# Pacing of the row gathers on the GpSimd queue in the last layer's edge sweep

A Trainium2 kernel in raw Bass, reviewed for correctness before it was run.

## The reference

~~~python
import numpy as np
import jax
import jax.numpy as jnp
def _softmax(x, axis=-1):
    return jax.nn.softmax(x, axis=axis)
def _gelu(x):
    return jax.nn.gelu(x, approximate=True)
def _silu(x):
    return jax.nn.silu(x)
def _sigmoid(x):
    return jax.nn.sigmoid(x)
def _layernorm(x, axis=-1, eps=1e-05):
    m = jnp.mean(x, axis=axis, keepdims=True)
    v = jnp.var(x, axis=axis, keepdims=True)
    return (x - m) / jnp.sqrt(v + eps)
def _scatter_add(tgt, idx, src, axis=0):
    return tgt.at[idx].add(src)
def _segment_sum(src, seg, n):
    return jax.ops.segment_sum(src, seg, n)
kernel_name = 'mk_gnn_preln_d4_gnn_r8_92187a'
def setup_inputs(seed: int=0):
    np.random.seed(seed)
    _w = jnp.asarray
    def _rec_inputs():
        import jax
        import jax.numpy as jnp
        _gk = jax.random.key(seed)
        x = -0.000202 + 1 * jax.random.normal(jax.random.fold_in(_gk, 1), (6250, 64), jnp.float32)
        _s = jax.random.randint(jax.random.fold_in(_gk, 2), (100000,), 0, 6250, jnp.int32)
        _d = jax.random.randint(jax.random.fold_in(_gk, 3), (100000,), 0, 6250, jnp.int32)
        _loop = jnp.arange(6250, dtype=jnp.int32)
        src = jnp.concatenate([_s, _d, _loop])
        dst = jnp.concatenate([_d, _s, _loop])
        _o = jnp.argsort(dst, stable=True)
        src = src[_o]
        dst = dst[_o]
        edge_attr_48 = 5.93493e-05 + 1.00006 * jax.random.normal(jax.random.fold_in(_gk, 12), (206250, 48), jnp.float32)
        edge_type_3 = jax.random.randint(jax.random.fold_in(_gk, 14), (206250,), 0, 3, jnp.int32)
        return (x, src, dst, edge_attr_48, edge_type_3)
    x, src, dst, edge_attr_48, edge_type_3 = _rec_inputs()
    def _L0_gnn_setup():
        import jax, jax.numpy as jnp
        import numpy as np
        N_NODES = 12500
        N_EDGES = 200000
        NODE_IN = 64
        EDGE_OUT = 48
        HIDDEN = 256
        NODE_OUT = 64
        def scatter_mean(src, index, dim_size):
            s = jax.ops.segment_sum(src, index, num_segments=dim_size)
            cnt = jax.ops.segment_sum(jnp.ones((src.shape[0],), src.dtype), index, num_segments=dim_size)
            return s / jnp.maximum(cnt, 1.0)[:, None]
        key = jax.random.key(seed)
        ks = jax.random.split(key, 8)
        x = jax.random.normal(ks[0], (N_NODES, NODE_IN), dtype=jnp.float32)
        edge_index = jax.random.randint(ks[1], (2, N_EDGES), 0, N_NODES, dtype=jnp.int64)
        edge_attr = jax.random.normal(ks[2], (N_EDGES, EDGE_OUT), dtype=jnp.float32)
        u = jax.random.normal(ks[3], (1, 16), dtype=jnp.float32)
        batch = jnp.zeros((N_NODES,), dtype=jnp.int64)
        fan1 = NODE_IN + EDGE_OUT
        W1 = jax.random.uniform(ks[4], (fan1, HIDDEN), minval=-1.0, maxval=1.0) / np.sqrt(fan1)
        b1 = jax.random.uniform(ks[5], (HIDDEN,), minval=-1.0, maxval=1.0) / np.sqrt(fan1)
        W2 = jax.random.uniform(ks[6], (HIDDEN, NODE_OUT), minval=-1.0, maxval=1.0) / np.sqrt(HIDDEN)
        b2 = jax.random.uniform(ks[7], (NODE_OUT,), minval=-1.0, maxval=1.0) / np.sqrt(HIDDEN)
        return {'x': x, 'edge_index': edge_index, 'edge_attr': edge_attr, 'u': u, 'batch': batch, 'W1': W1, 'b1': b1, 'W2': W2, 'b2': b2}
    _L0_gnn_all = _L0_gnn_setup()
    _L0_gnn_in = {k: v for k, v in _L0_gnn_all.items() if k in ('u', 'W1', 'b1', 'W2', 'b2')}
    del _L0_gnn_all
    def _L1_gnn_setup():
        import jax, jax.numpy as jnp
        import numpy as np
        N_NODES = 12500
        key = jax.random.key(seed)
        k1, k2, k3 = jax.random.split(key, 3)
        x = jax.random.normal(k1, (N_NODES, 64), dtype=jnp.float32)
        edge_index = jax.random.randint(k2, (2, 156250), 0, N_NODES, dtype=jnp.int64)
        W = jax.random.normal(k3, (128, 64), dtype=jnp.float32) * (1.0 / np.sqrt(128.0))
        b = jnp.zeros((64,), dtype=jnp.float32)
        return {'x': x, 'edge_index': edge_index, 'W': W, 'b': b}
    _L1_gnn_all = _L1_gnn_setup()
    _L1_gnn_in = {k: v for k, v in _L1_gnn_all.items() if k in ('W', 'b')}
    del _L1_gnn_all
    def _L2_gnn_setup():
        import jax, jax.numpy as jnp
        import numpy as np
        N, E, D, H = (6250, 62500, 64, 8)
        LN_EPS = 1e-05
        SM_EPS = 1e-16
        SLOPE = 0.2
        def layer_norm(x, g, b):
            mu = jnp.mean(x, axis=-1, keepdims=True)
            var = jnp.mean((x - mu) ** 2, axis=-1, keepdims=True)
            return (x - mu) * jax.lax.rsqrt(var + LN_EPS) * g + b
        key = jax.random.key(seed)
        ks = jax.random.split(key, 12)
        glorot = lambda k, shape: jax.random.normal(k, shape, jnp.float32) * np.sqrt(2.0 / (shape[0] + shape[-1]))
        return {'x': jax.random.normal(ks[0], (N, D), jnp.float32), 'edge_index': jax.random.randint(ks[1], (2, E), 0, N, jnp.int64), 'W_att': glorot(ks[2], (D, H * D)), 'att_src': glorot(ks[3], (H, D)), 'att_dst': glorot(ks[4], (H, D)), 'bias_att': jnp.zeros((D,), jnp.float32), 'W1': glorot(ks[5], (D, 2 * D)), 'b1': jnp.zeros((2 * D,), jnp.float32), 'W2': glorot(ks[6], (2 * D, D)), 'b2': jnp.zeros((D,), jnp.float32), 'ln1_g': jnp.ones((D,), jnp.float32), 'ln1_b': jnp.zeros((D,), jnp.float32), 'ln2_g': jnp.ones((D,), jnp.float32), 'ln2_b': jnp.zeros((D,), jnp.float32)}
    _L2_gnn_all = _L2_gnn_setup()
    _L2_gnn_in = {k: v for k, v in _L2_gnn_all.items() if k in ('W_att', 'att_src', 'att_dst', 'bias_att', 'W1', 'b1', 'W2', 'b2', 'ln1_g', 'ln1_b', 'ln2_g', 'ln2_b')}
    del _L2_gnn_all
    def _L3_gnn_setup():
        import jax, jax.numpy as jnp
        import numpy as np
        N_NODES = 12500
        N_EDGES = 125000
        IN_DIM = 64
        OUT_DIM = 64
        NUM_REL = 3
        key = jax.random.key(seed)
        ks = jax.random.split(key, 6)
        x = jax.random.normal(ks[0], (N_NODES, IN_DIM), dtype=jnp.float32)
        edge_index = jax.random.randint(ks[1], (2, N_EDGES), 0, N_NODES, dtype=jnp.int64)
        edge_type = jax.random.randint(ks[2], (N_EDGES,), 0, NUM_REL, dtype=jnp.int64)
        scale = 1.0 / np.sqrt(IN_DIM)
        W_rel = jax.random.uniform(ks[3], (NUM_REL, OUT_DIM, IN_DIM), dtype=jnp.float32, minval=-scale, maxval=scale)
        W_self = jax.random.uniform(ks[4], (OUT_DIM, IN_DIM), dtype=jnp.float32, minval=-scale, maxval=scale)
        b_self = jax.random.uniform(ks[5], (OUT_DIM,), dtype=jnp.float32, minval=-scale, maxval=scale)
        return {'x': x, 'edge_index': edge_index, 'edge_type': edge_type, 'W_rel': W_rel, 'W_self': W_self, 'b_self': b_self}
    _L3_gnn_all = _L3_gnn_setup()
    _L3_gnn_in = {k: v for k, v in _L3_gnn_all.items() if k in ('W_rel', 'W_self', 'b_self')}
    del _L3_gnn_all
    return {'x': x, 'src': src, 'dst': dst, 'edge_attr_48': edge_attr_48, 'edge_type_3': edge_type_3, 'L0_gnn_u': _L0_gnn_in['u'], 'L0_gnn_W1': _L0_gnn_in['W1'], 'L0_gnn_b1': _L0_gnn_in['b1'], 'L0_gnn_W2': _L0_gnn_in['W2'], 'L0_gnn_b2': _L0_gnn_in['b2'], 'L1_gnn_W': _L1_gnn_in['W'], 'L1_gnn_b': _L1_gnn_in['b'], 'L2_gnn_W_att': _L2_gnn_in['W_att'], 'L2_gnn_att_src': _L2_gnn_in['att_src'], 'L2_gnn_att_dst': _L2_gnn_in['att_dst'], 'L2_gnn_bias_att': _L2_gnn_in['bias_att'], 'L2_gnn_W1': _L2_gnn_in['W1'], 'L2_gnn_b1': _L2_gnn_in['b1'], 'L2_gnn_W2': _L2_gnn_in['W2'], 'L2_gnn_b2': _L2_gnn_in['b2'], 'L2_gnn_ln1_g': _L2_gnn_in['ln1_g'], 'L2_gnn_ln1_b': _L2_gnn_in['ln1_b'], 'L2_gnn_ln2_g': _L2_gnn_in['ln2_g'], 'L2_gnn_ln2_b': _L2_gnn_in['ln2_b'], 'L3_gnn_W_rel': _L3_gnn_in['W_rel'], 'L3_gnn_W_self': _L3_gnn_in['W_self'], 'L3_gnn_b_self': _L3_gnn_in['b_self']}
def reference(x, src, dst, edge_attr_48, edge_type_3, L0_gnn_u, L0_gnn_W1, L0_gnn_b1, L0_gnn_W2, L0_gnn_b2, L1_gnn_W, L1_gnn_b, L2_gnn_W_att, L2_gnn_att_src, L2_gnn_att_dst, L2_gnn_bias_att, L2_gnn_W1, L2_gnn_b1, L2_gnn_W2, L2_gnn_b2, L2_gnn_ln1_g, L2_gnn_ln1_b, L2_gnn_ln2_g, L2_gnn_ln2_b, L3_gnn_W_rel, L3_gnn_W_self, L3_gnn_b_self):
    import jax
    import jax.numpy as jnp
    def _L0_gnn_ref(x, edge_index, edge_attr, u, batch, W1, b1, W2, b2):
        import jax, jax.numpy as jnp
        import numpy as np
        N_NODES = 12500
        N_EDGES = 200000
        NODE_IN = 64
        EDGE_OUT = 48
        HIDDEN = 256
        NODE_OUT = 64
        def scatter_mean(src, index, dim_size):
            s = jax.ops.segment_sum(src, index, num_segments=dim_size)
            cnt = jax.ops.segment_sum(jnp.ones((src.shape[0],), src.dtype), index, num_segments=dim_size)
            return s / jnp.maximum(cnt, 1.0)[:, None]
        edge_attr_agg = scatter_mean(edge_attr, edge_index[0], x.shape[0])
        combined = jnp.concatenate([x, edge_attr_agg], axis=1)
        h = jax.nn.relu(combined @ W1 + b1)
        return h @ W2 + b2
    def _L1_gnn_ref(x, edge_index, W, b):
        import jax, jax.numpy as jnp
        import numpy as np
        N_NODES = 12500
        n = x.shape[0]
        row, col = (edge_index[0], edge_index[1])
        neigh = jax.ops.segment_sum(x[row], col, num_segments=n)
        count = jax.ops.segment_sum(jnp.ones_like(col, dtype=x.dtype), col, num_segments=n)
        count = jnp.where(count == 0, jnp.asarray(1.0, x.dtype), count)
        neigh = neigh / count[:, None]
        x_aggr = jnp.concatenate([x, neigh], axis=-1)
        out = x_aggr @ W + b
        return jax.nn.relu(out)
    def _L2_gnn_ref(x, edge_index, W_att, att_src, att_dst, bias_att, W1, b1, W2, b2, ln1_g, ln1_b, ln2_g, ln2_b):
        import jax, jax.numpy as jnp
        import numpy as np
        N, E, D, H = (6250, 62500, 64, 8)
        LN_EPS = 1e-05
        SM_EPS = 1e-16
        SLOPE = 0.2
        def layer_norm(x, g, b):
            mu = jnp.mean(x, axis=-1, keepdims=True)
            var = jnp.mean((x - mu) ** 2, axis=-1, keepdims=True)
            return (x - mu) * jax.lax.rsqrt(var + LN_EPS) * g + b
        n = x.shape[0]
        h = (x @ W_att).reshape(n, H, D)
        a_src = jnp.einsum('nhc,hc->nh', h, att_src)
        a_dst = jnp.einsum('nhc,hc->nh', h, att_dst)
        loops = jnp.arange(n, dtype=edge_index.dtype)
        src = jnp.concatenate([edge_index[0], loops])
        dst = jnp.concatenate([edge_index[1], loops])
        e = a_src[src] + a_dst[dst]
        e = jnp.where(e > 0, e, SLOPE * e)
        m = jax.ops.segment_max(e, dst, num_segments=n)
        e = jnp.exp(e - m[dst])
        s = jax.ops.segment_sum(e, dst, num_segments=n)
        alpha = e / (s[dst] + SM_EPS)
        msg = alpha[:, :, None] * h[src]
        out = jax.ops.segment_sum(msg, dst, num_segments=n)
        att_out = out.mean(axis=1) + bias_att
        x1 = layer_norm(att_out + x, ln1_g, ln1_b)
        ff = jax.nn.relu(x1 @ W1 + b1) @ W2 + b2
        return layer_norm(ff + x1, ln2_g, ln2_b)
    def _L3_gnn_ref(x, edge_index, edge_type, W_rel, W_self, b_self):
        import jax, jax.numpy as jnp
        import numpy as np
        N_NODES = 12500
        N_EDGES = 125000
        IN_DIM = 64
        OUT_DIM = 64
        NUM_REL = 3
        out = x @ W_self.T + b_self
        src = x[edge_index[0]]
        msg = jnp.zeros((src.shape[0], W_rel.shape[1]), dtype=x.dtype)
        for r in range(W_rel.shape[0]):
            msg = msg + jnp.where((edge_type == r)[:, None], src @ W_rel[r].T, 0.0)
        out = out.at[edge_index[1]].add(msg)
        return jax.nn.relu(out)
    edge_index = jnp.stack([src, dst])
    batch0 = jnp.zeros((6250,), jnp.int32)
    h = jnp.maximum(_layernorm(x, axis=-1), 0.0)
    x = x + _L0_gnn_ref(h, edge_index, edge_attr_48, L0_gnn_u, batch0, L0_gnn_W1, L0_gnn_b1, L0_gnn_W2, L0_gnn_b2)
    h = jnp.maximum(_layernorm(x, axis=-1), 0.0)
    x = x + _L1_gnn_ref(h, edge_index, L1_gnn_W, L1_gnn_b)
    h = jnp.maximum(_layernorm(x, axis=-1), 0.0)
    x = x + _L2_gnn_ref(h, edge_index, L2_gnn_W_att, L2_gnn_att_src, L2_gnn_att_dst, L2_gnn_bias_att, L2_gnn_W1, L2_gnn_b1, L2_gnn_W2, L2_gnn_b2, L2_gnn_ln1_g, L2_gnn_ln1_b, L2_gnn_ln2_g, L2_gnn_ln2_b)
    h = jnp.maximum(_layernorm(x, axis=-1), 0.0)
    x = x + _L3_gnn_ref(h, edge_index, edge_type_3, L3_gnn_W_rel, L3_gnn_W_self, L3_gnn_b_self)
    return x
_drawn_inputs = setup_inputs
def setup_inputs(seed=0):
    import zlib
    import numpy as np
    out = dict(_drawn_inputs(seed))
    spreads = {'L1_gnn_b': (0.0, 0.1),
     'L2_gnn_bias_att': (0.0, 0.1),
     'L2_gnn_b1': (0.0, 0.331),
     'L2_gnn_b2': (0.0, 0.1),
     'L2_gnn_ln1_g': (1.0, 0.2),
     'L2_gnn_ln1_b': (0.0, 0.1),
     'L2_gnn_ln2_g': (1.0, 0.2),
     'L2_gnn_ln2_b': (0.0, 0.1)}
    factors = {'edge_attr_48': 3.158,
     'L2_gnn_att_src': 8.0,
     'L2_gnn_att_dst': 8.0,
     'L3_gnn_b_self': 3.989}
    for name, (base, spread) in spreads.items():
        noise = np.random.default_rng([zlib.crc32(name.encode()), seed]).standard_normal(out[name].shape)
        drawn = base * np.exp(spread * noise) if base else spread * noise
        out[name] = jnp.asarray(drawn.astype(out[name].dtype))
    for name, factor in factors.items():
        out[name] = (out[name] * factor).astype(out[name].dtype)
    return out
~~~

## The kernel before

This version passed the check below.

Parts that the change does not touch are left out, as marked.

~~~python
import concourse.bass as bass
from concourse import mybir
from contextlib import ExitStack
f32, i32, bf16 = mybir.dt.float32, mybir.dt.int32, mybir.dt.bfloat16
ALU = mybir.AluOpType
ACT = mybir.ActivationFunctionType
X = mybir.AxisListType.X
P = 128
D = 64
FE = 48
HEADS = 8
HD = HEADS * D
HALF = 26
NACC = 4
JB = 7
BD = 16
GROUP = 4
QUAD = 8
RING = 6
TRING = 16
TSEMS = 4
SUMS0 = 2
GATES = 8
AHEAD = 6
SPLITS = 3
WORDS = SPLITS * HEADS // 2
ROW = D + 1 + WORDS
KEPT = D + 2
BIG = 1e30
BN = 4
HOTS = 4
GP = 12
HS = 18
NZ = HALF - HS
ZB = 10
LN_EPS = 1e-5
# ... lines 37 to 39 left out
class Chain:
    KINDS = ("c", "hw", "sw") + tuple(f"side{n}{t}" for n in range(4) for t in ("", "hw"))
    UNIT = {k: 1 if k == "c" or k[-1].isdigit() else 16 for k in KINDS}
# ... lines 43 to 45 left out
    def prepare(self):
        used = {s[2] for s in self.steps} | ({"c", "pace"} if self.loops else set())
        self.sem = {k: self.ctx.enter_context(self.nc.semaphore(f"{self.name}_{k}")) for k in sorted(used)}
# ... lines 49 to 108 left out
def build(nc, x, src, dst, edge_attr, edge_type, w0a, b0a, w0b, b0b, w1, b1, watt, att_s, att_d, batt, wf1, bf1, wf2,
          bf2, g1, be1, g2, be2, w3, b3, out):
    N, E = x.shape[0], src.shape[0]
    T = -(-E // (P * 2 * HALF)) * 2 * HALF
    EP = P * T
    J = -(-(N + 1) // (P * JB)) * JB
    NP = P * J
    HI = NP // P
    TF = E // P
    REST = E - TF * P
    DUMP = NP
    TAILE = E - (P - 1) * T
    PN, TAILN = N // J, N - N // J * J
    NB = NP // BD
    NQ = -(-(EP // P + NB) // (QUAD * RING)) * RING
    KP = NQ * QUAD
    KW = -(-KP // P)
    TW = -(-T // P)
    TU = -(-T // QUAD)
    NG2 = -(-TU // P)
    BP = NB // 4
    NH = BD * HEADS
    KW4 = -(-(EP // P + NP // BN) // P)
    KP4 = KW4 * P
    HB = HI * BN
    HP = P // 2
    assert TF == T - 1 and 0 < REST < P and 0 < TAILE <= T and HI <= P and PN == P - 1 and 0 < TAILN < J
    def dram(name, shape, dt=f32):
        return nc.dram_tensor(name, shape, dt).ap()
# ... lines 138 to 161 left out
    with top:
        def sb(name, shape, dt=f32, ctx=top):
            return ctx.enter_context(nc.sbuf_tensor(name, shape, dt))
        def sem(name, into=None):
            if into is None:
                return top.enter_context(nc.semaphore(name))
            into.append(nc.alloc_semaphore(name))
# ... lines 169 to 172 left out
        banks = top.enter_context(nc.psum_tensor("banks", [P, 8, 512], f32))
# ... lines 174 to 194 left out
        def normalise(ch, dst_t, src_t, tmp, relu=True, gain=None, shift=None):
            full = [P, J, D]
            s3, q3 = st[:, :].unsqueeze(2), st2[:, :].unsqueeze(2)
            V = "vector"
# ... lines 199 to 331 left out
        V = "vector"
# ... lines 333 to 348 left out
        GROUPS = [(r, min(r + 4, HS)) for r in range(0, HS, 4)]
        NG = len(GROUPS)
        assert NG % 2 and 2 * HS % NACC == 0
        W0 = FE + 1
        ZA = -(-J // ZB)
        ZW = [min(ZB, J - a * ZB) * W0 for a in range(ZA)]
        HAT = ps[ZA - 1][:, 448:448 + HI]
# ... lines 356 to 505 left out
        with ExitStack() as ctx:
# ... lines 507 to 521 left out
            HOTG = [(k * HALF // NG, (k + 1) * HALF // NG) for k in range(NG)]
            assert max(b - a for a, b in HOTG) <= 6
            TT = -(-(T + HALF) // P)
            LOOPS = T // (2 * HALF)
# ... lines 526 to 536 left out
            HH = 2 * LOOPS
# ... lines 538 to 854 left out
        with ExitStack() as ctx:
# ... lines 856 to 867 left out
            V = "vector"
            NCH = J // JB
            PARTS = [(0, 4), (4, JB)]
# ... lines 871 to 1046 left out
        with ExitStack() as ctx:
            NT = 2 * KW4
            HT = HP - GP
            NQD = HT // 4
            MM = 2 * HI
            CHUNK = [m * MM // (NQD - 1) for m in range(NQD)]
# ... lines 1053 to 1073 left out
            NA = 6
# ... lines 1075 to 1392 left out
        UD = 4
        UH = UD * HEADS
        UNITS = [(g, q) for g in range(4) for q in range(BD // UD)]
        NU = len(UNITS)
# ... lines 1397 to 1414 left out
        EARLY = 1
# ... lines 1416 to 1418 left out
        with ExitStack() as ctx:
# ... lines 1420 to 1451 left out
            NL = 2 * KW + NG2
# ... lines 1453 to 1469 left out
            ROWS = [s * HEADS for s in range(SPLITS)] + [SPLITS * HEADS, SPLITS * HEADS + 4]
# ... lines 1471 to 1473 left out
            NCH = J // JB
            PARTS = [(0, 4), (4, JB)]
# ... lines 1476 to 1480 left out
            s_neigh = [sem(f"nodes1_rows{c}", used) for c in range(NCH)]
            (s_w, s_att, s_wlog, s_tr, s_ht, s_asd, s_pk, s_hx, s_const, s_thru, s_rows, s_cnt, s_idx,
             s_f, s_wt, s_out, s_es, s_lf, s_lt, s_lout, s_kl, s_kls, s_fresh, s_sel, s_sf, s_st, s_sc) = (
                sem(f"l2p_{n}", used) for n in (
# ... lines 1485 to 1500 left out
            with nc.Block() as block:
# ... lines 1502 to 1571 left out
                def _(e):
# ... lines 1573 to 1586 left out
                    def turn_pair(c):
                        e.wait_ge(s_mean, c + 1)
                        if c == 0:
                            e.wait_ge(s_copy, 1)
                            e.wait_ge(s_rows, 2)
                        for k, (a, b) in enumerate(PARTS):
                            if c:
# ... lines 1594 to 1730 left out
                def _(e):
# ... lines 1732 to 1735 left out
                    e.wait_ge(s_thru, 2)
                    e.tensor_copy(thru[:, :], ps[0][:, 0:NB]).then_inc(s_rows, 1)
                    e.tensor_copy(tilerow[:, :], ps[1][:, 0:NB]).then_inc(s_rows, 1)
                    e.wait_ge(s_rows, 2)
                    e.wait_ge(s_const, 1)
                    for w in range(KW):
# ... lines 1742 to 1880 left out
        ROUNDS = NQ // RING
        HALFQ = QUAD // GROUP
        W1 = D + 1
        with ExitStack() as ctx:
# ... lines 1885 to 1895 left out
            s_kept = [sem(f"l2_kept_stored{u}") for u in range(RING)]
            (s_there, s_pace, s_pace_sp, s_neq, s_as, s_tag, s_tagc, s_y, s_small, s_wrap, s_exp, s_turn, s_prob, s_sum, s_first, s_half,
             s_begun, s_step, s_run, s_slope) = (sem(f"l2_{n}") for n in (
                "tiles_there", "pace", "pace_of_signals", "node_tags", "logit_tags", "tags_t", "tags_copied", "logits", "small", "wrapped", "exps",
                "exps_t", "prob", "sums", "first_sums", "half_run", "run_begun", "run_step", "run", "slope"))
            SMALL = 9
# ... lines 1902 to 1920 left out
            SMALL_SUM = "clamped from below where it is made, and the blocks and tiles that it counts are given by the shapes"
            flat = gathered[:, :, :, :].rearrange("p g r f -> p (g r f)")
            LIMIT = (TRING * QUAD - 1) * ROW
# ... lines 1924 to 1926 left out
            with nc.Block() as block:
                @block.gpsimd
                def _(e):
                    for g in range(EARLY, TU):
                        if g >= TRING:
                            if g % GATES == 0:
                                gates = loaded(gate[0:1, g:g + GATES], mybir.EngineType.Pool, 1, NQ)
                            e.wait_ge(s_sum, (gates[g % GATES] & 511) + SUMS0)
                            e.sem_inc(s_pace, 1)
                        if g >= TSEMS:
                            e.wait_ge(s_tile[g % TSEMS], 16 * QUAD * (g // TSEMS) + 16)
                            e.sem_inc(s_pace, 1)
                        for r in range(QUAD):
                            gather_tile(e, min(g * QUAD + r, T - 1), gathered[:, g % TRING, r, :], g % TSEMS)
# ... lines 1941 to 2185 left out
        with ExitStack() as ctx:
            GR = 4
# ... lines 2188 to 2202 left out
            N_TYP = 1 + 16 * (len(rows_of(P - 1)) + 1)
# ... lines 2204 to 2326 left out
        with ExitStack() as ctx:
# ... lines 2328 to 2339 left out
            NCH = J // JB
            PARTS = [(0, 4), (4, JB)]
            ROUNDS3 = [(j, min(j + 2, JB)) for j in range(0, JB, 2)]
            NR = len(ROUNDS3)
# ... lines 2344 to 2519 left out
                        if t < NCH:
                            root(s_v1, 2 * t + 2, 0, t, s_r1)
                        if 2 <= t < NCH + 2:
                            root(s_v2, 2 * (t - 2) + 1, 1, t - 2, s_r2)
                        if 1 <= t < NCH + 1:
                            relu(t - 1)
                        if t >= 3:
                            copy_h(t - 3)
                            relations_out(t - 3, 0)
                            relations_out(t - 3, 1)
                        if 2 <= t < NCH + 2:
                            square(s_c3, 3 * (t - 2) + 3, hs, 2, t - 2, s_q3, s_v3, 0)
                        if t >= 3:
                            relations_out(t - 3, 2)
                            relations_out(t - 3, 3)
                @block.tensor
                def _(e):
                    def turn_x1(c):
                        e.wait_ge(s_x1, c + 1)
                        for k, (a, b) in enumerate(PARTS):
                            if c:
                                e.wait_ge(s_xc, 2 * (c - 1) + k + 1)
                            if c > 2:
                                e.wait_ge(s_hc, 2 * (c - 3) + k + 1)
                            for j in range(a, b):
                                last = e.transpose(ps[k][0:D, (j - a) * P:(j - a + 1) * P], x1[:, c * JB + j, :], ident[:, :])
                            last.then_inc(s_xt, 1)
                    def up(c):
                        for k, (a, b) in enumerate(PARTS):
                            e.wait_ge(s_xc, 2 * c + k + 1)
                            if c:
                                e.wait_ge(s_hid, 2 * (c - 1) + k + 1)
                            e.matmul(ps[2 + k][:, 0:(b - a) * P], wf1_s[:, :], xt[:, a * P:b * P], start=True, stop=True)\
                             .then_inc(s_up, 1)
                    def down(c):
                        if c:
                            e.wait_ge(s_c2, 3 * (c - 1) + 1)
                        for k, (a, b) in enumerate(PARTS):
                            e.wait_ge(s_hid, 2 * c + k + 1)
                            for j in range(a, b):
                                last = e.matmul(ps[4][:, j * D:(j + 1) * D], hid[:, j * P:(j + 1) * P], wf2_s[:, :],
                                                start=True, stop=True)
                        last.then_inc(s_down, 1)
                    def turn_h(c):
                        e.wait_ge(s_h, c + 1)
                        for k, (a, b) in enumerate(PARTS):
                            e.wait_ge(s_xc, 2 * min(c + 2, NCH - 1) + k + 1)
                            if c:
                                e.wait_ge(s_hc, 2 * (c - 1) + k + 1)
                            for j in range(a, b):
                                last = e.transpose(ps[k][0:D, (j - a) * P:(j - a + 1) * P], hs[:, c * JB + j, :], ident[:, :])
                            last.then_inc(s_ht, 1)
                    def relate(c, k):
                        a, b = ROUNDS3[k]
                        n = NR * c + k
                        e.wait_ge(s_hc, 2 * c + (1 if b <= PARTS[0][1] else 2))
                        if n > 2:
                            e.wait_ge(s_ev, 2 * (n - 2))
                        for j in range(a, b):
                            last = e.matmul(ps[5 + n % 3][:, (j - a) * 4 * D:(j - a + 1) * 4 * D], ht[:, j * P:(j + 1) * P],
                                            w3_s[:, :], start=True, stop=True)
                        last.then_inc(s_mul, 1)
                    e.wait_ge(s_w3, 32)
                    for t in range(1, NCH + 3):
                        if t < NCH + 1:
                            turn_x1(t - 1)
                            up(t - 1)
                            down(t - 1)
                        if t >= 3:
                            turn_h(t - 3)
                            for k in range(NR):
                                relate(t - 3, k)
        with ExitStack() as ctx:
            ND = 5
            NGA = HALF - ND
            LP = T // (2 * HALF)
            NDT = 2 * LP * ND
            SLOTS = HALF + 1
            NJ = J // JB
            WJ = JB * D
            WR = 3 * D
            PAIRS = [(0, 2), (2, 4), (4, ND)]
            NPR = len(PAIRS)
            NPART = 3
            CB = [(c, min(c + P, NDT)) for c in range(0, NDT, P)]
            g = [sb(f"rows_l3_{h}", [P, HALF, D], f32, ctx) for h in range(2)]
            keep, sums = (sb(n, [P, D, SLOTS], f32, ctx) for n in ("same_by_feature", "sums_by_feature"))
            parts3 = sb("h_parts", [P, NPART, J * D], bf16, ctx)
            w3_s = sb("w3_again", [D, 4 * D], f32, ctx)
            dig = sb("dense_digits", [P, 5, NDT], f32, ctx)
            dig_i = sb("dense_digits_i", [P, NDT], i32, ctx)
            code_t = sb("dense_codes_t", [P, len(CB) * P], f32, ctx)
            rowb = [sb(f"dense_code_rows{h}", [P, ND * P], f32, ctx) for h in range(2)]
            hot = [sb(f"dense_onehot{h}", [P, NJ, ND * P], bf16, ctx) for h in range(2)]
            col = sb("dense_columns", [P, NJ], f32, ctx)
            unit = sb("dense_one", [P, 1], f32, ctx)
            mask_j = sb("dense_mask_j", [P, NDT * JB], f32, ctx)
            mask_r = sb("dense_mask_r", [P, NDT * 3], f32, ctx)
            spare = hs[:, :, :].rearrange("p j f -> p (j f)")
            spent = [0]
            def borrow(n):
                spent[0] += n
                return spare[:, spent[0] - n:spent[0]]
            prod = [borrow(WJ).rearrange("p (j f) -> p j f", f=D) for b in range(2)]
            hrow = borrow(ND * D).rearrange("p (m f) -> p m f", f=D)
            hrow_t = [borrow(2 * P)[0:D, :] for k in range(NPR)]
            prod_r = borrow(2 * WR).rearrange("p (m r f) -> p m r f", r=3, f=D)
            gap = borrow(ND * P).bitcast(bf16).rearrange("p (k a) -> p k a", k=2)
            turned = banks[:, 0:4, :].rearrange("p b c -> p (b c)")[:, 0:D * SLOTS].rearrange("p (f s) -> p f s", f=D)
            l3_sems = []
            s_rows = [sem(f"l3_rows{h}", l3_sems) for h in range(2)]
            s_st = [sem(f"l3_store{h}", l3_sems) for h in range(2)]
            s_code_row = [sem(f"l3_code_rows{h}", l3_sems) for h in range(2)]
            (s_idx, s_pace, s_turned, s_scan, s_back, s_dig, s_parts, s_code, s_codec, s_codest, s_mask, s_w3, s_hot, s_tile,
             s_masked, s_hrow, s_ht, s_htc, s_rel, s_relm, s_dense, s_col, s_gap) = (sem(f"l3_{n}", l3_sems) for n in (
                "staged", "pace", "turned", "scanned", "turned_back", "digits", "parts", "codes_turned", "codes_copied",
                "codes_stored", "masks", "weights", "onehots", "tiles", "tiles_masked", "h_rows", "h_rows_turned",
                "h_rows_t_copied", "relations", "relations_masked", "dense_rows", "columns", "gaps"))
            HOT_RUNS = [(0, 2), (2, 4), (4, 6), (6, NJ)]
            NH = len(HOT_RUNS)
            def count(i, h):
                return i * 2 + h
            def before(i, h, n=1):
                k = h - n
                return i + k // 2, k % 2
            def real(i, h):
                return not isinstance(i, int) or 0 <= 2 * i + h < 2 * LP
            def sweep(turn, after):
                def run_all(e):
                    for h in range(2):
                        turn(e, 0, h)
                    with e.Fori(0, LP - 2) as i:
                        for h in range(2):
                            turn(e, i + 1, h)
                    for h in range(2):
                        turn(e, LP - 1, h)
                    for h in range(after):
                        turn(e, LP, h)
                return run_all
            def bank_t(k):
                return ps[6][0:D, k * 2 * P:(k + 1) * 2 * P] if k < 2 else ps[7][0:D, 2 * WR:2 * WR + P]
            with nc.Block() as block:
                @block.scalar
                def _(e):
                    def stage_index(hh, h):
                        e.copy(idx[h][:, :], src_i[:, bass.ds(hh * HALF, HALF)]).then_inc(s_idx, 1)
                    def onehots(i, h, lo, hi):
                        n = count(i, h)
                        if lo == 0:
                            e.wait_ge(s_code_row[h], i * 16 + 16)
                            if not isinstance(i, int) or i:
                                e.wait_ge(s_tile, (n - 1) * ND)
                        for q in range(lo, hi):
                            a, b = HOT_RUNS[q]
                            if q or not isinstance(n, int) or n:
                                e.wait_ge(s_hot, n * NH + q)
                            for k in range(a, b):
                                last = e.activation(gap[:, k - a, :], rowb[h][:, :], ACT.Square, bias=col[:, k:k + 1])
                            last.then_inc(s_gap, 1)
                            e.wait_ge(s_gap, n * NH + q + 1)
                            e.activation(hot[h][:, a:b, :], gap[:, 0:b - a, :], ACT.Relu, bias=unit[:, 0:1], scale=-1.0)\
                             .then_inc(s_hot, 1)
                    def body(i, h, more):
                        hh = i * 2 + h
                        if more:
                            onehots(i + 1, h, 0, 2)
                        e.wait_ge(s_rows[h], i * 16 * NGA + 16 * NGA)
                        e.wait_ge(s_dense, hh * NPR + NPR)
                        e.wait_ge(s_scan, hh + 1)
                        e.copy(turned[:, :, 0], sums[:, :, HALF])
                        e.copy(turned[:, :, 1:SLOTS], g[h][:, :, :].rearrange("p r f -> p f r"))
                        e.copy(keep[:, :, 1:SLOTS], bc(same[:, bass.ds(hh * HALF, HALF)].unsqueeze(1), [P, D, HALF]))\
                         .then_inc(s_turned, 1)
                        if more:
                            e.wait_ge(s_turned, hh + 1)
                            stage_index(hh + 2, h)
                            onehots(i + 1, h, 2, NH)
                        e.wait_ge(s_scan, hh + 2)
                        e.wait_ge(s_st[h], i * 16 + 16)
                        e.copy(run[h][:, :, :], sums[:, :, 1:SLOTS].rearrange("p f r -> p r f")).then_inc(s_back, 1)
                    e.sem_inc(s_back, 1)
                    for h in range(2):
                        stage_index(h, h)
                    e.wait_ge(s_col, NJ + 1)
                    e.wait_ge(s_parts, 2 * NPART - 1)
                    for h in range(2):
                        onehots(0, h, 0, NH)
                    with e.Fori(0, LP - 1) as i:
                        for h in range(2):
                            body(i, h, True)
                    for h in range(2):
                        body(LP - 1, h, False)
                @block.gpsimd
                def _(e):
                    with e.Fori(0, LP) as i:
                        for h in range(2):
                            hh = i * 2 + h
                            e.wait_ge(s_idx, hh + 1)
                            e.sem_inc(s_pace, 1)
                            for r in range(NGA):
                                e.indirect_dma_start(g[h][:, r, :], None, y3_d,
                                                     bass.IndirectOffsetOnAxis(ap=idx[h][:, r:r + 1], axis=0))\
                                 .then_inc(s_rows[h], 16)
                @block.sync
                def _(e):
                    for h in range(2):
                        e.dma_start(per_edge(run_d)[:, h:h + 1, :], xs[:, 0:1, :]).then_inc(s_st[h], 16)
                    e.dma_start(w3_s[:, :], w3).then_inc(s_w3, 16)
                    e.wait_ge(s_codec, len(CB))
                    for a, b in CB:
                        e.dma_start(srct_d[a * P:b * P].rearrange("(t p) -> t p", p=P), code_t[0:b - a, a:a + P])\
                         .then_inc(s_codest, 16)
                    e.wait_ge(s_codest, 16 * len(CB))
                    def load(i, h):
                        e.dma_start(rowb[h][:, :], srct_d[bass.ds(count(i, h) * ND * P, ND * P)].partition_broadcast(P))\
                         .then_inc(s_code_row[h], 16)
                    def store(i, h):
                        e.wait_ge(s_back, count(i, h) + 2)
                        e.dma_start(per_edge(run_d)[:, bass.ds(count(i, h) * HALF, HALF), :], run[h][:, :, :])\
                         .then_inc(s_st[h], 16)
                    def load_ahead(i, h):
                        e.wait_ge(s_hot, count(i, h) * NH + NH)
                        load(i + 1, h)
                    for h in range(2):
                        load(0, h)
                    for h in range(2):
                        e.wait_ge(s_st[h], 16)
                    load_ahead(0, 0)
                    with e.Fori(0, LP - 2) as i:
                        load_ahead(i, 1)
                        store(i, 0)
                        load_ahead(i + 1, 0)
                        store(i, 1)
                    load_ahead(LP - 2, 1)
                    for i in (LP - 2, LP - 1):
                        for h in range(2):
                            store(i, h)
                    for h in range(2):
                        e.wait_ge(s_st[h], 16 * (LP + 1))
                @block.vector
                def _(e):
                    e.memset(sums[:, :, HALF:SLOTS], 0.0)
                    e.memset(keep[:, :, 0:1], 0.0).then_inc(s_scan, 1)
                    e.sem_inc(s_masked, 2)
                    e.sem_inc(s_hrow, 2)
                    e.sem_inc(s_htc, NPR)
                    def digits():
                        row, typ, p, j1, code = (dig[:, n, :] for n in range(5))
                        e.tensor_copy(row.rearrange("p (h r) -> p h r", r=ND),
                                      src_i[:, :].rearrange("p (h r) -> p h r", r=HALF)[:, :, NGA:HALF]).then_inc(s_dig, 1)
                        e.wait_ge(s_dig, 1)
                        e.tensor_scalar(typ, row, NP - 0.5, None, ALU.is_gt)
                        e.tensor_scalar(p, row, 2 * NP - 0.5, None, ALU.is_gt).then_inc(s_dig, 1)
                        e.wait_ge(s_dig, 2)
                        e.tensor_tensor(typ, typ, p, ALU.add).then_inc(s_dig, 1)
                        e.wait_ge(s_dig, 3)
                        e.scalar_tensor_tensor(row, typ, -float(NP), row, ALU.mult, ALU.add).then_inc(s_dig, 1)
                        e.wait_ge(s_dig, 4)
                        e.tensor_scalar(dig_i[:, :], row, 21400.0, None, ALU.mult).then_inc(s_dig, 1)
                        e.wait_ge(s_dig, 5)
                        e.tensor_scalar(dig_i[:, :], dig_i[:, :], 20, None, ALU.logical_shift_right).then_inc(s_dig, 1)
                        e.wait_ge(s_dig, 6)
                        e.tensor_copy(p, dig_i[:, :]).then_inc(s_dig, 1)
                        e.wait_ge(s_dig, 7)
                        e.scalar_tensor_tensor(row, p, -float(J), row, ALU.mult, ALU.add).then_inc(s_dig, 1)
                        e.wait_ge(s_dig, 8)
                        e.tensor_scalar(dig_i[:, :], row, 9363.0, None, ALU.mult).then_inc(s_dig, 1)
                        e.wait_ge(s_dig, 9)
                        e.tensor_scalar(dig_i[:, :], dig_i[:, :], 16, None, ALU.logical_shift_right).then_inc(s_dig, 1)
                        e.wait_ge(s_dig, 10)
                        e.tensor_copy(j1, dig_i[:, :]).then_inc(s_dig, 1)
                        e.wait_ge(s_dig, 11)
                        e.scalar_tensor_tensor(code, j1, float(P), p, ALU.mult, ALU.add)
                        e.scalar_tensor_tensor(row, j1, -float(JB), row, ALU.mult, ALU.add).then_inc(s_dig, 1)
                        e.memset(unit[:, :], 1.0).then_inc(s_col, 1)
                        for k in range(NJ):
                            e.tensor_scalar(col[:, k:k + 1], part_no[:, :], -1.0, -float(k * P), ALU.mult, ALU.add)\
                             .then_inc(s_col, 1)
                        e.wait_ge(s_code, 1)
                        for a, b in CB:
                            e.tensor_copy(code_t[0:b - a, a:a + P], ps[4][0:b - a, a:a + P]).then_inc(s_codec, 1)
                    def split():
                        for n in range(NPART):
                            if n:
                                e.wait_ge(s_parts, 2 * n)
                            e.tensor_copy(parts3[:, n, :], hs[:, :, :].rearrange("p j f -> p (j f)")).then_inc(s_parts, 1)
                            if n < NPART - 1:
                                e.wait_ge(s_parts, 2 * n + 1)
                                flat = hs[:, :, :].rearrange("p j f -> p (j f)")
                                e.tensor_tensor(flat, flat, parts3[:, n, :], ALU.subtract).then_inc(s_parts, 1)
                    def masks():
                        e.wait_ge(s_dig, 12)
                        e.tensor_tensor(mask_j[:, :].rearrange("p (t j) -> p t j", j=JB),
                                        bc(iota[:, 0:JB].unsqueeze(1), [P, NDT, JB]),
                                        bc(dig[:, 0, :].unsqueeze(2), [P, NDT, JB]), ALU.is_equal)
                        e.tensor_tensor(mask_r[:, :].rearrange("p (t r) -> p t r", r=3),
                                        bc(iota[:, 0:3].unsqueeze(1), [P, NDT, 3]),
                                        bc(dig[:, 1, :].unsqueeze(2), [P, NDT, 3]), ALU.is_equal).then_inc(s_mask, 1)
                    def link_and_bias():
                        e.tensor_scalar(link[:, :, :], link[:, :, :], linkf[:, 0:1], None, ALU.is_equal)
                        e.tensor_tensor(own[:, :, :], own[:, :, :], bc(b3_s[:, :].unsqueeze(1), [P, J, D]), ALU.add)
                    def select(i, h, m):
                        t, b = count(i, h) * ND + m, (h + m) % 2
                        k = [m < hi for lo, hi in PAIRS].index(True)
                        e.wait_ge(s_tile, t + 1)
                        e.wait_ge(s_hrow, t + 1)
                        e.tensor_tensor(prod[b][:, :, :], ps[4 + b][:, 0:WJ].rearrange("p (j f) -> p j f", f=D),
                                        bc(mask_j[:, bass.ds(t * JB, JB)].unsqueeze(2), [P, JB, D]), ALU.mult)\
                         .then_inc(s_masked, 1)
                        e.wait_ge(s_masked, t + 3)
                        e.wait_ge(s_ht, count(i, h) * NPR + k + 1)
                        e.tensor_reduce(hrow[:, m, :], prod[b][:, :, :].rearrange("p j f -> p f j"), X, ALU.add)\
                         .then_inc(s_hrow, 1)
                    def turned_rows(i, h, k):
                        n, w = count(i, h) * NPR + k, PAIRS[k][1] - PAIRS[k][0]
                        e.wait_ge(s_ht, n + NPR + 1)
                        e.wait_ge(s_rel, n + 1)
                        e.tensor_copy(hrow_t[k][:, 0:w * P], bank_t(k)[:, 0:w * P]).then_inc(s_htc, 1)
                    def relation(i, h, k):
                        (lo, hi), n = PAIRS[k], count(i, h) * NPR + k
                        w = hi - lo
                        e.wait_ge(s_rel, n + NPR + 1)
                        if not isinstance(n, int) or n:
                            e.wait_ge(s_dense, n)
                        e.tensor_tensor(prod_r[:, 0:w, :, :],
                                        ps[7][:, 0:w * WR].rearrange("p (m r f) -> p m r f", r=3, f=D),
                                        bc(mask_r[:, bass.ds((count(i, h) * ND + lo) * 3, w * 3)]
                                           .rearrange("p (m r) -> p m r", r=3).unsqueeze(3), [P, w, 3, D]), ALU.mult)\
                         .then_inc(s_relm, 1)
                        e.wait_ge(s_relm, n + 1)
                        if k == 0 and (not isinstance(i, int) or i):
                            e.wait_ge(s_turned, count(i, h) - 1)
                        e.tensor_reduce(g[h][:, NGA + lo:NGA + hi, :],
                                        prod_r[:, 0:w, :, :].rearrange("p m r f -> p m f r"), X, ALU.add).then_inc(s_dense, 1)
                    def scan(i, h):
                        hh = count(i, h)
                        e.wait_ge(s_turned, hh + 1)
                        e.wait_ge(s_back, hh + 1)
                        e.tensor_tensor_scan(sums[:, :, :].rearrange("p f r -> p (f r)"),
                                             keep[:, :, :].rearrange("p f r -> p (f r)"),
                                             turned[:, :, :].rearrange("p f r -> p (f r)"), 0.0, ALU.mult, ALU.add)\
                         .then_inc(s_scan, 1)
                    def turn(e, i, h):
                        last, here = before(i, h), real(i, h)
                        if real(*before(i, h, 2)):
                            scan(*before(i, h, 2))
                        if here:
                            select(i, h, 0)
                        if real(*last):
                            relation(*last, 1)
                            turned_rows(*last, 2)
                        if here:
                            select(i, h, 1)
                        if real(*last):
                            relation(*last, 2)
                        if here:
                            select(i, h, 2)
                            turned_rows(i, h, 0)
                            select(i, h, 3)
                            relation(i, h, 0)
                            select(i, h, 4)
                            turned_rows(i, h, 1)
                        if isinstance(i, int) and i == LP - 1 and h == 0:
                            link_and_bias()
                    digits()
                    split()
                    masks()
                    e.wait_ge(s_mask, 1)
                    sweep(turn, 2)(e)
                @block.tensor
                def _(e):
                    e.sem_inc(s_ht, NPR)
                    e.sem_inc(s_rel, NPR)
                    e.wait_ge(s_dig, 12)
                    for a, b in CB:
                        last = e.transpose(ps[4][0:b - a, a:a + P], dig[:, 4, a:b], ident[:, :])
                    last.then_inc(s_code, 1)
                    e.wait_ge(s_codec, len(CB))
                    e.wait_ge(s_parts, 2 * NPART - 1)
                    e.wait_ge(s_w3, 16)
                    def tile(i, h, m):
                        t, b = count(i, h) * ND + m, (h + m) % 2
                        if m == 0:
                            e.wait_ge(s_hot, count(i, h) * NH + NH)
                        e.wait_ge(s_masked, t + 1)
                        for k in range(NJ):
                            for n in range(NPART):
                                last = e.matmul(ps[4 + b][:, 0:WJ], hot[h][:, k, m * P:(m + 1) * P],
                                                parts3[:, n, k * WJ:(k + 1) * WJ], start=(k == 0 and n == 0),
                                                stop=(k == NJ - 1 and n == NPART - 1))
                        last.then_inc(s_tile, 1)
                    def turn_rows(i, h, k):
                        (lo, hi), n = PAIRS[k], count(i, h) * NPR + k
                        e.wait_ge(s_hrow, count(i, h) * ND + hi + 2)
                        e.wait_ge(s_htc, n + 1)
                        for m in range(lo, hi):
                            last = e.matmul(bank_t(k)[:, (m - lo) * P:(m - lo + 1) * P], hrow[:, m, :], ident[:, :], start=True,
                                            stop=True)
                        last.then_inc(s_ht, 1)
                    def relate(i, h, k):
                        (lo, hi), n = PAIRS[k], count(i, h) * NPR + k
# ... lines 2921 to 2947 left out
        with ExitStack() as ctx:
            res = sb("rel_sum", [P, J, D], f32, ctx)
            NCH = J // JB
# ... lines 2951 to 3001 left out
def kernel(**inputs):
# ... lines 3003 to 3020 left out
    for name, a in given.items():
        a = _np.ascontiguousarray(a)
        arrays[f"in_{name}"] = a
        args.append(nc.dram_tensor(f"in_{name}", a.shape, mybir.dt.from_np(a.dtype), kind="ExternalInput").ap())
    args.append(nc.dram_tensor("out", g["x"].shape, f32, kind="ExternalOutput").ap())
# ... lines 3026 to 3029 left out
~~~

## The change

The last layer's edge sweep gathers 21 rows per half trip from `y3_d` into `g[h]`, and until now issued all of them at once. The change bounds how many indirect DMAs are outstanding: from the third gather of a half trip on, the queue first waits on the half's own counter `s_rows[h]`, so that about two gathers are in flight at a time. Each wait is carried by a `sem_inc` on `s_pace`, as the wait for the staged indices already is. Data flow, consumers and totals are meant to stay as they were.

~~~diff
--- before.py
+++ after.py
@@ -2716,8 +2716,11 @@
                             hh = i * 2 + h
                             e.wait_ge(s_idx, hh + 1)
                             e.sem_inc(s_pace, 1)
                             for r in range(NGA):
+                                if r > 1:
+                                    e.wait_ge(s_rows[h], i * 16 * NGA + 16 * (r - 1))
+                                    e.sem_inc(s_pace, 1)
                                 e.indirect_dma_start(g[h][:, r, :], None, y3_d,
                                                      bass.IndirectOffsetOnAxis(ap=idx[h][:, r:r + 1], axis=0))\
                                  .then_inc(s_rows[h], 16)
                 @block.sync
~~~

## The check

The check is the build for the chip, then a run in the instruction-level simulator with its race detector on. The run must end, and the outputs must be finite and agree with the reference within bounds. The ways it can end:

A. it passes
B. a data race: two accesses to the same memory (SBUF, PSUM or DRAM) that nothing orders, a PSUM bank conflict among them
C. a semaphore race: a wait that different increments can meet, or an increment or clear that is not ordered with a wait and can change what the wait sees
D. deadlock or hang: instructions wait on each other for ever, whether the build finds the cycle, the simulator stops, or the run times out
E. NaN or inf turns up in an output or on the way
F. wrong values: finite, but they differ from the reference by more than the check allows
G. a read of memory that was never written or still holds another tile's data, or an access out of bounds
H. the build refuses the kernel: no space, an operand or instruction that the hardware rules do not allow, or a check of the builder such as low-precision accumulation
I. the chip stops the program with an error

## The review, before the run

**Sizes.** E = 206250 and P·2·HALF = 6656, so T = 31·52 = 1612 and LP = 31. NGA = 26 − 5 = 21. Each trip of the GpSimd loop issues 21 gathers for each h, and each gather adds 16 to `s_rows[h]`. One half trip therefore adds 336, and the whole loop adds 10416.

**The new wait, counted (least trust).** Before gather r the queue runs `e.wait_ge(s_rows[h], i * 16 * NGA + 16 * (r - 1))`. At that point gathers 0 to r−1 of this trip have been issued, which can bring the counter to 336·i + 16·r. The threshold is one DMA short of that.

Take i = 0, h = 0, r = 2. Gathers 0 and 1 are both outstanding and the wait asks for 16. Gather 0 alone can meet it, gather 1 alone can meet it, and so can a mixture such as 9 from one and 7 from the other. At r = 3 the wait asks for 32 with gathers 0 to 2 issued. The r = 2 wait proved neither of the first two gathers complete, so the ambiguity carries forward.

Nothing orders the completions. Both gathers come from the same queue, but the Trainium skill's "DMA: Bandwidth & Descriptors" says that DMAs sharing a queue are not ordered in completion. It also says that two in-flight DMAs on one semaphore can fill each other's count. This is a wait that different increments can meet, repeated 19 times per half trip.

**Contrast with the rest of the code.** The visible DMA waits ask for everything issued on their semaphore so far.
- The scalar engine waits for `i * 16 * NGA + 16 * NGA`.
- `s_codest` is waited for at `16 * len(CB)`, and `s_st[h]` has one store in flight.
- The layer-2 gathers rotate over `TSEMS` semaphores. They wait for `16 * QUAD * (g // TSEMS) + 16` before reusing one, so the previous group there is complete first.

The new wait breaks that pattern. A sound bound of two could use two semaphores per half, alternating by r, each waited for in full.

**Does it harm data?** Nothing reads `g[h]` on the strength of the partial wait. The scalar engine still waits for all 336 before `e.copy(turned[:, :, 1:SLOTS], ...)`. Values should therefore be right even if the wait passes early. The exposure is to a detector that judges the semaphore itself.

**Carry-over between trips: safe.** Gathers of trip i+1 need `s_idx` at hh + 3. `stage_index(hh + 2, h)` comes after the scalar engine's full wait on `s_rows[h]`, so no gather of the previous trip on this h is still in flight.

**Reuse of `g[h]` and `idx[h]`: safe.** Staging also follows `e.wait_ge(s_turned, hh + 1)`, so rows 0 to 20 of `g[h]` have been read. `idx[h]` is rewritten only after every gather that uses it has landed. DVE writes only rows from NGA up.

**Deadlock: none found.** Each wait is below what has already been issued on its own semaphore, and the gathers depend on nothing later. Pool stalls only on its own DMAs. Finishing h = 0 before h = 1 matches the order in which the scalar engine consumes them.

**`s_pace`: safe.** It rises from 62 to 62·20 = 1240, and the visible layer-3 code never waits on it. Pool alone increments it there.

**Build: low risk.** The threshold is an affine expression of the loop variable, the same form as the scalar engine's wait. No memory or semaphore is added.

**Shapes, uninitialised reads, numerics, PSUM: unchanged.** The gather's operands are as before, and no bank is touched.

**Time.** 1302 gathers now run about two at a time, which is slower but finite.

The remaining doubt is whether the simulator treats gathers from one GpSimd queue as completing in order. If it does, the waits are unambiguous and the version passes. The care taken with `TSEMS` suggests that it does not.

Chances: A 24, B 3, C 67, D 2, E 0, F 1, G 0, H 2, I 1.

Forecast: C.

## The result

The version failed with a semaphore race.

~~~text
SemaphoreRace: Pool (I-22006) waits for semaphore $227 l3_rows0 >= 16, which can be met by Pool (I-21995) (incremented it to 16) and also by Pool (I-21998) (incremented it to 32): on hardware the wait may pass after either.
~~~

## The repair

A later version passed the same check. Against the failing version:

~~~diff
--- before.py
+++ after.py
@@ -1927,20 +1927,20 @@
             with nc.Block() as block:
                 @block.gpsimd
                 def _(e):
                     for g in range(EARLY, TU):
                         if g >= TRING:
                             if g % GATES == 0:
                                 gates = loaded(gate[0:1, g:g + GATES], mybir.EngineType.Pool, 1, NQ)
                             e.wait_ge(s_sum, (gates[g % GATES] & 511) + SUMS0)
                             e.sem_inc(s_pace, 1)
-                        if g >= TSEMS:
-                            e.wait_ge(s_tile[g % TSEMS], 16 * QUAD * (g // TSEMS) + 16)
+                        if g > EARLY:
+                            e.wait_ge(s_tile[(g - 1) % TSEMS], 16 * QUAD * ((g - 1) // TSEMS + 1) + 16)
                             e.sem_inc(s_pace, 1)
                         for r in range(QUAD):
                             gather_tile(e, min(g * QUAD + r, T - 1), gathered[:, g % TRING, r, :], g % TSEMS)
                 @block.scalar
                 def _(e):
                     e.sem_inc(s_exp, 2)
                     e.sem_inc(s_prob, 1)
                     e.sem_inc(s_tagc, 1)
                     places_act = [None]
@@ -2711,21 +2711,18 @@
                         body(LP - 1, h, False)
                 @block.gpsimd
                 def _(e):
                     with e.Fori(0, LP) as i:
                         for h in range(2):
                             hh = i * 2 + h
                             e.wait_ge(s_idx, hh + 1)
                             e.sem_inc(s_pace, 1)
                             for r in range(NGA):
-                                if r > 1:
-                                    e.wait_ge(s_rows[h], i * 16 * NGA + 16 * (r - 1))
-                                    e.sem_inc(s_pace, 1)
                                 e.indirect_dma_start(g[h][:, r, :], None, y3_d,
                                                      bass.IndirectOffsetOnAxis(ap=idx[h][:, r:r + 1], axis=0))\
                                  .then_inc(s_rows[h], 16)
                 @block.sync
                 def _(e):
                     for h in range(2):
                         e.dma_start(per_edge(run_d)[:, h:h + 1, :], xs[:, 0:1, :]).then_inc(s_st[h], 16)
                     e.dma_start(w3_s[:, :], w3).then_inc(s_w3, 16)
                     e.wait_ge(s_codec, len(CB))
~~~

## Which parts matter

Each of these was run through the same check:

- only the part of the repair at lines 1936 to 1937 (from `if g >= TSEMS:`) of the failing version: failed with a semaphore race, as before
- only the part of the repair at lines 2720 to 2722 (from `if r > 1:`) of the failing version: passed the check

## Why

**The fault.** The change adds this in front of each gather with `r > 1`:

`e.wait_ge(s_rows[h], i * 16 * NGA + 16 * (r - 1))`

Every gather of a half trip increments the same `s_rows[h]` by 16. Before gather r is issued, gathers 0 to r−1 of the trip have been issued, so the counter can reach 336·i + 16·r (NGA is 21). The threshold lies 16 below that. It therefore asks for a partial sum of increments from gathers that may still be in flight together.

**How the message comes about.** The threshold equals 16 only where 336·i + 16·(r − 1) = 16, which means i = 0 and r = 2. The name `l3_rows0` means h = 0. So the reported wait is the first new one to be executed. Order of events on Pool:

1. Gather 0 is issued, with +16 on `s_rows[0]`.
2. Gather 1 is issued, with +16 on `s_rows[0]`. Nothing lies between the two, because the new block starts at `r > 1`.
3. Pool waits for `s_rows[0]` >= 16.

In the simulator one gather took the counter to 16 and the other to 32, as the message says: "(incremented it to 16)" and "(incremented it to 32)". Nothing in the code orders their completions. Either can supply the 16, so the passing of the wait does not say which gather has landed. The same form recurs at 19 values of r in each half trip. The tool names only the first.

**What the repair does.** It deletes the three lines from `if r > 1:`. The run with only that part passed, so this is the cure. For these lines it restores the earlier version, which also passed. It is a real cure and does not merely silence the check, because no wait on an intermediate value of `s_rows[h]` remains in the lines shown. The wait left there on that semaphore is the scalar engine's `i * 16 * NGA + 16 * NGA`, which needs every gather issued so far. The next gathers on that half wait for `s_idx`, which is staged after it. The price is that the bound on outstanding gathers in this layer is gone.

**What has nothing to do with it.** The other part replaces the wait under `if g >= TSEMS:` in the layer-2 gather loop by one on the preceding group. The run with that part alone failed with a semaphore race as before. Both forms of that wait ask for all the groups issued so far on one of the `TSEMS` semaphores. By the formulas, and leaving aside group 0, which this loop does not issue, the new form leaves one group of `QUAD` gathers in flight where the old one allowed four. The increment behind the extra `+ 16` is in lines left out above.

**A fix that keeps the bound (not run).** Give each half two semaphores, chosen by r % 2. Before gather r, wait until the chosen one has everything issued on it, which is (increments of earlier trips) + 16·(r // 2). The scalar engine would then wait for both totals. At most one gather would be in flight per semaphore, so each threshold could be met in only one way.

**Not settled.** The evidence does not show whether the bound in layer 3 was needed for anything, or how long the paced loop would have taken.

## On a chip

The ambiguity is real on a chip: the Trainium skill's "DMA: Bandwidth & Descriptors" says that two DMAs in flight on one semaphore can fill each other's count, so the wait can pass with neither gather complete. By the code, no wrong value should follow, because `g[h]` is read only after the scalar engine's wait for the full total; what is lost is the assurance of which gather has finished, and with it the bound of about two in flight. No chip run is shown.

## The review in hindsight

The forecast was right, and so was the cause. The deciding step was to set the threshold against the increments already issued: "Take i = 0, h = 0, r = 2. Gathers 0 and 1 are both outstanding and the wait asks for 16." The tool reported exactly that wait, `l3_rows0 >= 16`, with two Pool instructions that can meet it.

The comparison with the other DMA waits helped too. The visible ones ask for everything issued on their semaphore, and the new one asks for 16 less.

The review also kept two questions apart: whether data is read too early, and whether the wait itself is unambiguous. It found the first safe and still forecast C. Its remaining doubt, that the simulator might treat gathers from one queue as completing in order, was settled against that by the result. No real flaw shows in the steps that bear on the result.

## What to carry to other kernels

When a change adds a wait on a semaphore that several DMAs increment, compare the threshold with the total already issued on it. A threshold below that total that more than one DMA still in flight could meet is a semaphore race, even if no data is read on the strength of it. Issue from one queue does not order the completions. To pace DMAs, wait for full totals, with one semaphore per DMA or group allowed in flight.
